# A change to a kernel

A Trainium2 kernel in raw Bass. Each change is traced through the code before it is run; then its result is given, and at the end why.

## The inputs

From the reference program:

~~~python
kernel_name = 'mk_lm_tower_d1_tok_ids768_r4_78cf5c'
~~~

The reference program's inputs, by name, type and shape:

~~~text
x: int32 [8, 512]
L0_tok_quantum_params: float32 [8000, 3, 6, 2]
L0_tok_post_w: float32 [192, 6]
L0_tok_post_b: float32 [192]
L0_attn_W_qkv: float32 [192, 576]
L0_attn_b_qkv: float32 [576]
L0_ffn_Wg: float32 [192, 8]
L0_ffn_W1: float32 [8, 192, 384]
L0_ffn_b1: float32 [8, 384]
L0_ffn_W2: float32 [8, 384, 192]
L0_ffn_b2: float32 [8, 192]
~~~

## The kernel

This version passes the check below. Parts that the changes do not touch are left out, as marked.

~~~python
import itertools
import math
from contextlib import ExitStack
import numpy as np
import concourse.bass as bass
from concourse import mybir
ALU = mybir.AluOpType
ACT = mybir.ActivationFunctionType
AX = mybir.AxisListType
F32 = mybir.dt.float32
I32 = mybir.dt.int32
U32 = mybir.dt.uint32
BF16 = mybir.dt.bfloat16
QUBITS = 6
LAYERS = 3
ANGLES = LAYERS * QUBITS * 2
# ... lines 17 to 22 left out
CHUNK_BATCHES = (4, 4)
def build(nc, token_ids, angles, emb_two, emb_raw, qkv_w, gate_w, up_w, down_w, out):
    P = 128
    TOKENS = token_ids.shape[0] * token_ids.shape[1]
    BATCHES, SEQ = token_ids.shape
    D = qkv_w.shape[1] // 3
    D1 = D - P
    K1 = D1 + 1
    TILES = SEQ // P
    T = TOKENS // P
    E = gate_w.shape[1]
    HID = up_w.shape[1] // E
    HC = HID // P
    SCALE = 1.0 / math.sqrt(D)
    REGION = TOKENS + P
    STEP = 4
    BLOCKS = 2 * TOKENS // P + E - 1
    STEPS = -(-BLOCKS // STEP)
    ROWS = E * REGION + 2 * STEP * P
    HALF = BATCHES // 2
    ENDS = tuple(range(HALF, BATCHES + 1))
# ... lines 44 to 50 stand in the diff
    CHUNKS = len(CHUNK_BATCHES)
    LAST = [sum(CHUNK_BATCHES[:c + 1]) for c in range(CHUNKS)]
    TILE0 = [(LAST[c] - CHUNK_BATCHES[c]) * TILES for c in range(CHUNKS)]
    COUNT = [n * TILES for n in CHUNK_BATCHES]
    CT = max(COUNT)
# ... lines 56 to 60 left out
    FEATURE_BATCHES = (1, 3, 1, 3)
    FEATURE_LAST = [sum(FEATURE_BATCHES[:p + 1]) for p in range(len(FEATURE_BATCHES))]
    POWERS = CHUNK_BATCHES[0] - 1
    USED = ANGLES - QUBITS
    F = P // TILES
    PU = QUBITS + 1
    UNIT = 2 * QUBITS + 3
    GATE = UNIT + 1
    SHARE, DEST = UNIT + 1, UNIT + 2
# ... lines 70 to 75 stand in the diff
    ctx = ExitStack()
    with ctx:
        def sb(name, shape, dt=F32):
            return ctx.enter_context(nc.sbuf_tensor(name, shape, dt))
# ... lines 80 to 99 stand in the diff
        pair_b = table("pair_b", QUBITS - 2, 2, 3)
        pair_e = table("pair_e", QUBITS - 1, 9)
        pair_s = table("pair_s", QUBITS - 1, 2)
        pair_d = table("pair_d", QUBITS - 1, 3)
# ... lines 104 to 114 left out
        ev = sb("ev", [P, T, F])
        u = sb("u", [P, T, F])
        ident = sb("ident", [P, P])
        ones = sb("ones", [P, P])
        before_f = sb("before_f", [P, P])
        before = sb("before", [P, P], BF16)
        ones_b = sb("ones_b", [P, P], BF16)
# ... lines 122 to 125 left out
        gelu_ahead = sb("gelu_ahead", [P, 1])
# ... lines 127 to 140 left out
        m2 = sb("m2", [P, D])
        m2_sum = sb("m2_sum", [P, 1])
        m2_mean = sb("m2_mean", [P, 1])
        m2c = sb("m2c", [P, D + 1])
        mt0 = sb("mt0", [P, P])
# ... lines 146 to 152 stand in the diff
        form_w = sb("form_w", [P, 2, E, E])
        form_p = sb("form_p", [P, CT, 2, E, PU])
        form_s = sb("form_s", [P, CT, 2, E])
# ... lines 156 to 165 stand in the diff
        w_rep = sb("w_rep", [P, 2, TILES, TILES, F])
        var1_p = sb("var1_p", [P, CT, PU])
        var1_s = sb("var1_s", [P, CT])
        ve1 = sb("ve1", [P, CT])
# ... lines 170 to 178 left out
        at = sb("at", [P, P])
        t2 = sb("t2", [P, TILES, GATE + E])
# ... lines 181 to 195 left out
        both = sb("both", [P, BATCHES + 1, TILES + 1, E], BF16)
# ... lines 197 to 201 left out
        a2t = sb("a2t", [P, P])
        hres = sb("hres", [P, BATCHES, TILES * D])
        count_i = sb("count_i", [P, RUNS, E], I32)
# ... lines 205 to 207 left out
        bound = sb("bound", [P, 1 + RUNS * E])
        base = sb("base", [P, RUNS, E])
        skip = sb("skip", [P, 2, RUNS * E - 1])
        past = sb("past", [P, RUNS * E - 1])
# ... lines 212 to 222 stand in the diff
                    "p (k x) -> p k x", k=2)]
        bank_a = ctx.enter_context(nc.psum_tensor("bank_a", [P, TILES, 512], F32))
        bank_b = ctx.enter_context(nc.psum_tensor("bank_b", [P, 2, 512], F32))
        bank_c = ctx.enter_context(nc.psum_tensor("bank_c", [P, 512], F32))
        bank_d = ctx.enter_context(nc.psum_tensor("bank_d", [P, 512], F32))
# ... lines 228 to 265 left out
        up_copied = sem("up_copied")
# ... lines 267 to 276 left out
        max_done = sem("max_done")
        w_rep_done = sem("w_rep_done")
        queries_done = sem("queries_done")
        queries_copied = sem("queries_copied")
        st_done = sem("st_done")
        exp_done = sem("exp_done")
# ... lines 283 to 286 left out
        at_done = sem("at_done")
        at_copied = sem("at_copied")
        t2_done = sem("t2_done")
        t2_copied = sem("t2_copied")
# ... lines 291 to 297 left out
        gates_done = sem("gates_done")
        a2t_done = sem("a2t_done")
        a2t_copied = sem("a2t_copied")
        h2_done = sem("h2_done")
        h2_copied = sem("h2_copied")
        slot_done = sem("slot_done")
# ... lines 304 to 311 stand in the diff
        hid_done = sem("hid_done")
        gelu_done = sem("gelu_done")
        y_mm = sem("y_mm")
        y_done = sem("y_done")
        added = [sem(f"added{n}") for n in range(RESULTS)]
        landed = sem("landed")
        up_ready = sem("up_ready")
        sums_in = [sem(f"sums_in{n}") for n in range(SUMS)]
        sum_done = sem("sum_done")
# ... lines 321 to 326 stand in the diff
                    return min(2 * end * SEQ // P + E - 1, BLOCKS)
        def part_of(b):
            return [b < n for n in FEATURE_LAST].index(True)
        def part_tiles(p):
            c = [FEATURE_LAST[p] <= n for n in LAST].index(True)
            first = (FEATURE_LAST[p] - FEATURE_BATCHES[p]) * TILES
# ... lines 333 to 335 left out
        def of(entry, n):
            tensor, dims = entry
# ... lines 338 to 340 left out
        def angle(table, c, layer, gate):
            first = (2 * layer + gate) * QUBITS
# ... lines 343 to 351 left out
        def _(sp):
            sp.dma_start(ids[:, :, :], ids_view).then_inc(ids_in, 16)
            sp.dma_start(lift[:, :, :], emb_two).then_inc(small_in, 16)
            sp.dma_start(wqkv0[:, :], qkv_w[0:P, :]).then_inc(small_in, 16)
            sp.dma_start(wqkv1[:, :], qkv_w[P:D + 1, :]).then_inc(small_in, 16)
            sp.dma_start(raw[:, :], emb_raw).then_inc(small_in, 16)
            sp.dma_start(wg0[:, :], gate_w[0:P, :]).then_inc(small_in, 16)
            sp.dma_start(wg1[:, :], gate_w[P:D, :]).then_inc(small_in, 16)
            sp.dma_start(up0[:, :, :], up_w[0:P, :].rearrange("p (e h) -> p e h", e=E)).then_inc(up_in, 16)
            sp.dma_start(up1[0:K1, :, :], up_w[P:D + 1, :].rearrange("p (e h) -> p e h", e=E)).then_inc(up_in, 16)
            sp.wait_ge(ev_done, 1)
            sp.wait_ge(pads_ready, 2)
            for e in range(E):
                sp.dma_start(routed[e * REGION:(e + 1) * REGION, :].rearrange("(p n) f -> p n f", p=P),
                             pad_rows[:, :, :]).then_inc(pads_out, 16)
# ... lines 367 to 374 stand in the diff
                    sp.wait_ge(sum_done, b - SUMS + 1)
                sp.dma_start(expert_sums[b % SUMS], shares_view[b]).then_inc(sums_in[b % SUMS], 16)
# ... lines 377 to 386 stand in the diff
            sp.wait_ge(exp_done, 2 * BATCHES)
            sp.wait_ge(context_done, BATCHES)
            for b in range(BATCHES):
                sp.wait_ge(landed, blocks_until(b))
# ... lines 391 to 394 left out
            sp.wait_ge(h2_out, 16 * BATCHES)
        @block.gpsimd
        def _(pool):
            steps = [0]
            def step(instruction):
                steps[0] += 1
                instruction.then_inc(pool_step, 1)
            def join():
                pool.wait_ge(pool_step, steps[0])
# ... lines 404 to 406 left out
            pool.affine_select(out=ident[:, :], in_=ident[:, :], compare_op=ALU.not_equal, fill=1.0, base=0,
                               pattern=[[-1, P]], channel_multiplier=1).then_inc(ident_done, 1)
# ... lines 409 to 638 left out
        def _(dve):
            steps = [0]
            def step(instruction):
                steps[0] += 1
                instruction.then_inc(dve_step, 1)
            def join():
                dve.wait_ge(dve_step, steps[0])
# ... lines 646 to 891 left out
            def chain_ends(c):
                n = COUNT[c]
                c2, s2 = cos_of(c, 1, 0), sin_of(c, 1, 0)
                z, end, m = of(z_exp, n), of(ends, n), of(z_tmp, n)
                closed = of(chain, n)
                last = closed[:, 4]
# ... lines 898 to 926 left out
            step(dve.memset(ones_b[:, :], 1.0))
            step(dve.memset(own_row[:, :], 0.0))
            step(dve.memset(ends_of[:, 0, :], 0.0))
# ... lines 930 to 935 stand in the diff
            step(dve.tensor_scalar(own_row[:, 0:1], own[:, :], float(P), None, ALU.mult))
            step(dve.memset(both[:, 0, TILES, :], 0.0))
# ... lines 938 to 940 left out
            dve.memset(pad_rows[:, :, DEST:DEST + 1].bitcast(I32), 2 * TOKENS).then_inc(pads_ready, 2)
            dve.wait_ge(lifted_done, 1)
            dve.tensor_copy(lqk0[:, :, :], bank_a[:, 0:2, 0:P])
            dve.tensor_copy(lqk1[:, :, :], bank_a[0:D1, 0:2, P:2 * P]).then_inc(lifted_copied, 1)
# ... lines 945 to 965 left out
            def weights():
# ... lines 967 to 993 left out
            def features(p):
                c, first, last = part_tiles(p)
                n = last - first
                tiles = slice(first, last)
                own = slice(first - TILE0[c], last - TILE0[c])
# ... lines 999 to 1006 left out
            def row_max(b, h):
                dve.wait_ge(s_done, 2 * b + h + 1)
                dve.tensor_reduce(nmax[:, b % 2, 2 * h:2 * h + 2], bank_a[:, 0:2, :], AX.X, ALU.max, negate=True
                                  ).then_inc(max_done, 1)
            def spread_max(b):
                dve.wait_ge(max_done, 2 * b + 2)
# ... lines 1013 to 1016 left out
            def context(b):
                dve.wait_ge(pv_done, b + 1)
                pu = bank_c[:, 0:P].rearrange("p (j f) -> p j f", f=F)[:, :, 0:E]
                step(dve.reciprocal(rinv[:, :], pu[:, :, PU]))
                join()
                dve.tensor_tensor(ev[:, b * TILES:(b + 1) * TILES, PU:UNIT], pu,
                                  rinv[:, :].unsqueeze(2).to_broadcast([P, TILES, E]), ALU.mult).then_inc(pu_done, 1)
            def shares(b):
# ... lines 1025 to 1033 left out
                join()
                dve.tensor_tensor(ev[:, b * TILES:(b + 1) * TILES, GATE:GATE + E], shared[:, 0], shared[:, 1], ALU.add
                                  ).then_inc(gates_done, 1)
# ... lines 1037 to 1042 stand in the diff
                step(dve.tensor_reduce(slot_r[:, :, :], slot_e[:, :, :, :], AX.X, ALU.add))
                join()
# ... lines 1045 to 1052 stand in the diff
                                       ALU.mult))
                join()
                step(dve.tensor_reduce(var2_s[:, :], var2_p[:, :, :], AX.X, ALU.add))
# ... lines 1056 to 1219 left out
            row_max(6, 0)
            shares(3)
            context(4)
# ... lines 1223 to 1233 stand in the diff
                join()
                step(dve.tensor_copy(ends_of[:, 1:RUNS + 1, :], count_i[:, :, :]))
                step(dve.tensor_copy(cum[:, 0, 1:RUNS + 1, E // 2:], count_i[:, :, :]))
                join()
                pad = E // 2
                for n, shift in enumerate((1, 2, 4)):
                    step(dve.tensor_tensor(cum[:, 1 - n % 2, 1:RUNS + 1, pad:], cum[:, n % 2, 1:RUNS + 1, pad:],
                                           cum[:, n % 2, 1:RUNS + 1, pad - shift:pad + E - shift], ALU.add))
                    join()
                upto = cum[:, 1, :, pad:]
                step(dve.tensor_tensor(before_run[:, :, :], upto[:, 0:RUNS, E - 1:E].to_broadcast([P, RUNS, E]),
                                       upto[:, 0:RUNS, :], ALU.subtract))
                join()
                step(dve.tensor_tensor(bound[:, 1:].rearrange("p (r e) -> p r e", e=E), before_run[:, :, :],
                                       upto[:, 1:RUNS + 1, :], ALU.add))
                join()
                step(dve.tensor_tensor(base[:, :, :], ends_of[:, 0:RUNS, :],
                                       bound[:, 0:RUNS * E].rearrange("p (r e) -> p r e", e=E), ALU.subtract))
                step(dve.tensor_scalar(past[:, :], bound[:, 1:RUNS * E], own[:, 0:1], None, ALU.is_le))
                join()
                step(dve.scalar_tensor_tensor(base[:, :, :], base[:, :, :], float(P),
                                              exp_row[:, :].unsqueeze(1).to_broadcast([P, RUNS, E]), ALU.mult, ALU.add))
                join()
                flat = base[:, :, :].rearrange("p r e -> p (r e)")
                step(dve.tensor_tensor(skip[:, 0, :], flat[:, 1:RUNS * E], flat[:, 0:RUNS * E - 1], ALU.subtract))
                join()
                step(dve.tensor_tensor(passed_by[:, :, :], skip[:, :, :],
                                       past[:, :].unsqueeze(1).to_broadcast([P, 2, RUNS * E - 1]), ALU.mult))
# ... lines 1262 to 1268 stand in the diff
                context_and_root(i - 1)
                join()
                root_square()
# ... lines 1272 to 1282 stand in the diff
                half = TILES // 2 * D
                for k in range(2):
                    for x in (slice(0, half), slice(half, 2 * half)):
                        total = dve.tensor_tensor(hres[:, b, x], hres[:, b, x], expert_sums[b % SUMS][:, k, x], ALU.add)
                        if k == 0:
                            step(total)
                    if k == 0:
# ... lines 1290 to 1296 stand in the diff
                    first = dve.value_load(t_i[m:m + 1, 1:2], min_val=0, max_val=(E - 1) * WIDE)
# ... lines 1298 to 1304 stand in the diff
            for b in range(STEPS - ADDS_FROM, BATCHES):
                add_experts(b)
        @block.scalar
        def _(act):
            def trig(p):
                c, first, last = angle_tiles(p)
                own = slice(first - TILE0[c], last - TILE0[c])
# ... lines 1312 to 1315 left out
                act.activation(cosine[:, c % 2, :, own], folded[:, own, 0:USED].rearrange("p t f -> p f t"), ACT.Sin,
                               bias=half_pi[:, 0:1], scale=-1.0).then_inc(trig_done, 1)
            def up_copy(e):
                act.wait_ge(up_done, e + 1)
                act.copy(wide[:, e, HC * D:WIDE], bank_a[:, e % TILES, 0:HID]).then_inc(up_copied, 1)
            def keys_copy(b):
                act.wait_ge(keys_done, b + 1)
                act.copy(keys_t[:, b % 3, :], bank_d[:, :]).then_inc(keys_copied, 1)
            def wt_copy(b):
                act.wait_ge(wt_done, b + 1)
                act.copy(wt[:, b % 2, :], bank_a[:, 3, 0:P]).then_inc(wt_copied, 1)
            def queries_copy(b):
                act.wait_ge(queries_done, b + 1)
# ... lines 1329 to 1338 stand in the diff
                    act.wait_ge(context_done, b)
                act.activation(prob[:, 2 * h:2 * h + 2, :], bank_b[:, :, :], ACT.Exp).then_inc(exp_done, 1)
            def context_copy(b):
                act.wait_ge(context_done, b + 1)
# ... lines 1343 to 1350 stand in the diff
                    act.wait_ge(keys_done, b - 1)
                act.copy(u_rep[:, b % 2, :, :, 0:SHIFT + 1],
# ... lines 1353 to 1361 left out
            def gap_exponent(b):
                act.wait_ge(gap_done, b + 1)
                if b > 0:
                    act.wait_ge(gates_done, b)
                act.activation(gap_e[:, :], gap_2[:, :], ACT.Exp).then_inc(gap_exp, 1)
# ... lines 1367 to 1422 left out
            h2_copy(0, 1)
            wt_copy(6)
            keys_copy(6)
# ... lines 1426 to 1457 stand in the diff
                if m >= STEP:
                    act.wait_ge(y_mm, m - STEP + 1)
                act.activation(hid[:, n, :], bank_a[:, n, 0:HID], ACT.Gelu).then_inc(gelu_done, 1)
            def xt_copy(s):
# ... lines 1462 to 1464 left out
                act.copy(xt[:, 0, :], bank_d[:, 0:P]).then_inc(xt_copied, 1)
            def weighted(m):
                act.wait_ge(y_mm, m + 1)
# ... lines 1468 to 1478 stand in the diff
            for m in range(BLOCKS + 1):
# ... lines 1480 to 1489 stand in the diff
            pe.wait_ge(centered, 2)
            for i in range(2):
                pe.transpose(bank_b[:, i, 0:P], lift[:, i, 0:P], ident[:, :])
                mm = pe.transpose(bank_b[0:K1, i, P:2 * P], lift[:, i, P:D + 1], ident[:, :])
            mm.then_inc(lift_done, 1)
# ... lines 1495 to 1510 left out
            pe.transpose(bank_c[0:K1, P:2 * P], m2c[:, P:D + 1], ident[:, :]).then_inc(m2t_done, 1)
# ... lines 1512 to 1526 left out
            def flat(tensor, b):
                return tensor[:, b * TILES:(b + 1) * TILES, :].rearrange("p j f -> p (j f)")
# ... lines 1529 to 1547 left out
            def queries(b):
                pe.wait_ge(w_spread, b + 1)
                pe.wait_ge(w_rep_done, b + 1)
                if b + 1 in CHUNK_START:
                    pe.wait_ge(queries_copied, b)
                else:
                    pe.wait_ge(keys_copied, min(b + 2, BATCHES))
                for j in range(TILES):
                    mm = pe.transpose(bank_d[:, j * P:(j + 1) * P],
                                      w_rep[:, b % 2, j, :, :].rearrange("p g f -> p (g f)"), ident[:, :])
                mm.then_inc(queries_done, 1)
            def both_scores(bt, bs, h):
# ... lines 1560 to 1570 left out
                for n in range(2):
                    if 0 <= bt < BATCHES:
                        k = 2 * h + n
                        r = slice(k * F, (k + 1) * F)
                        mm = pe.matmul(bank_b[:, n, :], keys_t[r, bt % 3, k * P:(k + 1) * P], queries_t[r, :],
                                       start=True, stop=True)
                        if n == 1:
                            mm.then_inc(st_done, 1)
                    if 0 <= bs < BATCHES:
                        j = 2 * (1 - h) + n
                        r = slice(j * F, (j + 1) * F)
                        mm = pe.matmul(bank_a[:, n, :], wt[r, bs % 2, :], keys_t[r, bs % 3, :], start=True, stop=True)
                        if n == 1:
                            mm.then_inc(s_done, 1)
            def context(b):
                pe.wait_ge(exp_done, 2 * b + 2)
                if b > 0:
                    pe.wait_ge(pu_done, b)
                if b >= 2:
                    pe.wait_ge(rank_read, b if b in CHUNK_START else b - 1)
                for k in range(TILES):
                    for j in range(TILES):
                        mm = pe.matmul(bank_c[j * F:(j + 1) * F, 0:P], u[:, b * TILES + k, :],
                                       prob[:, k, j * P:(j + 1) * P], start=(k == 0), stop=(k == TILES - 1),
                                       skip_group_check=True)
                mm.then_inc(context_done, 1)
            def merged(b):
                pe.wait_ge(context_copied, b + 1)
                pe.transpose(bank_c[:, 0:P], context_t[:, :], ident[:, :]).then_inc(pv_done, 1)
            def a_transpose(b):
# ... lines 1601 to 1612 stand in the diff
                pe.wait_ge(mask_done, b + 1)
# ... lines 1614 to 1619 stand in the diff
                          both[:, b, TILES:TILES + 1, :].to_broadcast([P, TILES, E]), start=False, stop=False,
                          skip_group_check=True)
                for j in range(1, TILES):
                    mm = pe.matmul(bank_c[:, at_col + j * E:at_col + TILES * E], ones_b[:, :],
                                   both[:, b, 0:TILES - j, :].rearrange("p j e -> p (j e)"), start=False,
                                   stop=(j == TILES - 1), skip_group_check=True)
                mm.then_inc(rank_done, 1)
            def a2_transpose(b):
                pe.wait_ge(gates_done, b + 1)
                pe.wait_ge(wt_copied, min(b + 6, BATCHES))
                if b > 0:
                    pe.wait_ge(h2_copied, 2 * b)
                pe.transpose(bank_a[:, 3, 0:P], flat(ev, b), ident[:, :]).then_inc(a2t_done, 1)
            def residual(b, h):
                pe.wait_ge(a2t_copied, b + 1)
                pe.wait_ge(t2_copied, b + 4 if b + 4 in CHUNK_START else min(b + 3, BATCHES))
                pe.wait_ge(wt_copied, min(b + 6, BATCHES))
                if 2 * b + h > 0:
                    pe.wait_ge(h2_copied, 2 * b + h)
                for n in range(2):
# ... lines 1640 to 1651 stand in the diff
                    queries(i)
                if i >= 1:
                    context(i - 1)
# ... lines 1655 to 1696 left out
            residual(0, 1)
            factor(6)
            keys(6)
# ... lines 1700 to 1734 stand in the diff
                else:
# ... lines 1736 to 1775 stand in the diff
    from concourse.bass_utils import run_bass_kernel_spmd
    x = np.ascontiguousarray(x)
# ... lines 1778 to 1780 left out
    tiles = x.shape[1] // 128
    wide = 128 // tiles
# ... lines 1783 to 1808 left out
    for name in arrays:
        arrays[name] = np.ascontiguousarray(arrays[name])
        aps.append(nc.dram_tensor(name, arrays[name].shape, mybir.dt.from_np(arrays[name].dtype),
                                  kind="ExternalInput").ap())
# ... lines 1813 to 1816 left out
~~~

## The check

Each version is built for the chip and then run in the instruction-level simulator with its race detector on. The run must end, and the outputs must be finite and agree with the reference within bounds. A version can fail by a data race, a semaphore race, a deadlock, NaN or inf, wrong values, a read of memory that it has not written, or a refusal by the build. The simulator fills memory that was never written with NaN and refuses most reads of bytes that still belong to an earlier tile.

## Change 1, to the kernel above

~~~diff
--- before.py
+++ after.py
@@ -44,7 +44,10 @@
     RUNS = len(ENDS) + 1
     EARLY = (2 * HALF * SEQ - E * (P - 1)) // P // STEP * STEP
     SUMS = 3
-    RESULTS = 8
+    RESULTS = 24
+    EARLY_STEPS = EARLY // STEP
+    TAIL_FIRST = 2 * STEP
+    TAIL_PIECES = 3 * (BATCHES - HALF) - 1
     LAG = 4
     ADDS_FROM = (2 * HALF * SEQ // P + E) // STEP + 4
     WIDE = HC * D + HID
@@ -70,6 +73,7 @@
     SHIFT = QUBITS + 2
     routed = nc.dram_tensor("routed", (ROWS, F), F32, kind="Internal").ap()
     shares_out = nc.dram_tensor("shares_out", (2 * TOKENS, D), F32, kind="Internal").ap()
+    up_rows = nc.dram_tensor("up_rows", (E * F, HID), F32, kind="Internal").ap()
     shares_view = shares_out.rearrange("(k b p j) d -> b p k (j d)", k=2, b=BATCHES, j=TILES)
     ids_view = token_ids.rearrange("b (p j) -> p b j", j=TILES)
     out_view = out.rearrange("b (p j) d -> b p (j d)", j=TILES)
@@ -80,20 +84,28 @@
         def sem(name):
             return ctx.enter_context(nc.semaphore(name))
         ids = sb("ids", [P, BATCHES, TILES], I32)
-        theta_all = sb("theta_all", [P, T, ANGLES])
+        circuit = sb("circuit", [P, T * ANGLES + 4 * USED * CT + QUBITS * (8 + 16) * CT + 32 * CT])
+        circuit_room = [circuit[:, :], 0]
+        def behind(room, pattern, **sizes):
+            size = int(np.prod(list(sizes.values())))
+            room[1] += size
+            return room[0][:, room[1] - size:room[1]].rearrange(pattern, **sizes)
+        theta_all = behind(circuit_room, "p (t a) -> p t a", t=T, a=ANGLES)
         angle_stages = sb("angle_stages", [P, 3, CT, ANGLES])
         turns, turned, folded = [angle_stages[:, i] for i in range(3)]
-        sine = sb("sine", [P, 2, USED, CT])
-        cosine = sb("cosine", [P, 2, USED, CT])
+        sine = behind(circuit_room, "p (c a t) -> p c a t", c=2, a=USED, t=CT)
+        cosine = behind(circuit_room, "p (c a t) -> p c a t", c=2, a=USED, t=CT)
         half_pi = sb("half_pi", [P, 1])
         def table(name, *dims):
             return sb(name, [P, int(np.prod(dims)) * CT]), dims
-        bloch = table("bloch", QUBITS, 8)
+        def circuit_table(*dims):
+            return behind(circuit_room, "p (x) -> p x", x=int(np.prod(dims)) * CT), dims
+        bloch = circuit_table(QUBITS, 8)
         turn = table("turn", QUBITS, 3)
         turn_s = table("turn_s", QUBITS)
         step_m = table("step_m", QUBITS - 2, 8)
-        chain = table("chain", QUBITS, 16)
-        chain_q = table("chain_q", 4, 2, 2, 2)
+        chain = circuit_table(QUBITS, 16)
+        chain_q = circuit_table(4, 2, 2, 2)
         ends = table("ends", 6)
         tails = table("tails", 6)
         parity = table("parity", QUBITS - 1, 2)
@@ -146,7 +158,7 @@
         mt1 = sb("mt1", [K1, P])
         own_i = sb("own_i", [P, 1], I32)
         own = sb("own", [P, 1])
-        own_row = sb("own_row", [P, 2])
+        own_row = sb("own_row", [P, 3])
         exp_row = sb("exp_row", [P, E])
         var2_w = sb("var2_w", [P, TILES, GATE + E])
         form_d = sb("form_d", [F, 2, E, E])
@@ -156,10 +168,6 @@
         up_room = [up0[:, :, :].rearrange("p e h -> p (e h)"), 0]
         up_room_1 = [up1[:, :, :].rearrange("p e h -> p (e h)"), 0]
         angle_room = [angle_stages[:, :, :, :].rearrange("p a t f -> p (a t f)"), 0]
-        def behind(room, pattern, **sizes):
-            size = int(np.prod(list(sizes.values())))
-            room[1] += size
-            return room[0][:, room[1] - size:room[1]].rearrange(pattern, **sizes)
         wide = sb("wide", [P, E, WIDE])
         wide_flat = wide[:, :, :].rearrange("p e x -> p (e x)")
         u_rep = sb("u_rep", [P, 2, TILES, TILES, F])
@@ -212,11 +220,20 @@
         passed_by = sb("passed_by", [P, 2, RUNS * E - 1])
         t_sum = sb("t_sum", [P, 2])
         t_i = sb("t_i", [P, 2], I32)
+        early_i = sb("early_i", [P, E], I32)
+        early_cum = sb("early_cum", [P, 2, E // 2 + E])
+        early_skip = sb("early_skip", [P, 3, E - 1])
+        early_past = sb("early_past", [P, E - 1])
+        early_by = sb("early_by", [P, 3, E - 1])
+        early_sum = sb("early_sum", [P, 3])
+        t_early = sb("t_early", [P, 3], I32)
         xt = sb("xt", [P, 1, P])
         xb = behind(up_room, "p (m f) -> p m f", m=BLOCKS, f=F)
         up_now = behind(up_room, "p (r h) -> p r h", r=2, h=HID)
-        y = behind(up_room_1, "p (n d) -> p n d", n=RESULTS, d=D)
+        expert_room = [circuit[:, :], 0]
+        y = behind(expert_room, "p (n d) -> p n d", n=RESULTS, d=D)
         hid = behind(up_room_1, "p (n h) -> p n h", n=STEP, h=HID)
+        up_early = [behind(up_room_1 if s < 4 else expert_room, "p (h) -> p h", h=HID) for s in range(EARLY_STEPS)]
         expert_sums = [prob[:, :, :].rearrange("p j s -> p (j s)")[:, 0:2 * TILES * D].rearrange("p (k x) -> p k x", k=2),
                 behind(angle_room, "p (k x) -> p k x", k=2, x=TILES * D),
                 form_p[:, :, :, :, :].rearrange("p t i e f -> p (t i e f)")[:, 0:2 * TILES * D].rearrange(
@@ -304,8 +321,10 @@
         scattered_early = sem("scattered_early")
         scattered_late = sem("scattered_late")
         h2_out = sem("h2_out")
-        count_done = sem("count_done")
         table_done = sem("table_done")
+        early_done = sem("early_done")
+        up_out = sem("up_out")
+        early_up_in = [sem(f"early_up_in{s}") for s in range(EARLY_STEPS)]
         block_in = [sem(f"block_in{s}") for s in range(STEPS)]
         xt_done = sem("xt_done")
         xt_copied = sem("xt_copied")
@@ -321,6 +340,15 @@
         passed = sem("passed")
         def blocks_of(s):
             return range(s * STEP, min(s * STEP + STEP, BLOCKS))
+        def table_of(m):
+            return t_early if m < EARLY else t_i
+        def tail_piece(m):
+            k = 2 * ((m - TAIL_FIRST) // STEP) + m % STEP
+            return k + 1 if m >= TAIL_FIRST and m % STEP < 2 and k < TAIL_PIECES else None
+        def tail_issued(m):
+            done = [tail_piece(n) for n in range(m) if tail_piece(n) is not None]
+            turned = HALF + 1 + len([k for k in done if k % 3 == 0])
+            return turned, 2 * HALF + len(done) - (turned - HALF - 1)
         def blocks_until(b):
             for end in ENDS:
                 if b < end:
@@ -367,8 +395,15 @@
             sp.dma_start(routed[E * REGION:ROWS, :].rearrange("(p n) f -> p n f", p=P),
                          pad_rows[:, 0:2 * STEP, :]).then_inc(pads_out, 16)
             sp.dma_start(wide[:, :, 0:HC * D], down_w.rearrange("p (e x) -> p e x", e=E)).then_inc(down_in, 16)
+            sp.wait_ge(up_copied, E)
+            sp.dma_start(up_rows.rearrange("(e f) h -> f e h", f=F), wide[0:F, :, HC * D:WIDE]).then_inc(up_out, 16)
+            def load_up(m):
+                row = sp.value_load(t_early[m:m + 1, 2:3], min_val=0, max_val=(E - 1) * F)
+                n = m % STEP
+                sp.dma_start(up_early[m // STEP][n * F:(n + 1) * F, :], up_rows[bass.ds(row, F), :]
+                             ).then_inc(early_up_in[m // STEP], 16)
             def load_block(m):
-                row = sp.value_load(t_i[m:m + 1, 0:1], min_val=0, max_val=ROWS - P)
+                row = sp.value_load(table_of(m)[m:m + 1, 0:1], min_val=0, max_val=ROWS - P)
                 sp.dma_start(xb[:, m, :], routed[bass.ds(row, P), :]).then_inc(block_in[m // STEP], 16)
             def load_sums(b):
                 if b >= SUMS:
@@ -377,10 +412,15 @@
             def store(b):
                 sp.wait_ge(sum_done, b + 1)
                 sp.dma_start(out_view[b], hres[:, b, :]).then_inc(h2_out, 16)
+            sp.wait_ge(early_done, 1)
+            sp.wait_ge(up_out, 16)
+            sp.wait_ge(scattered_early, 16 * 2 * TILES * HALF)
+            for s in range(EARLY_STEPS):
+                for m in blocks_of(s):
+                    load_block(m)
+                for m in blocks_of(s):
+                    load_up(m)
             sp.wait_ge(table_done, 1)
-            sp.wait_ge(scattered_early, 16 * 2 * TILES * HALF)
-            for m in range(EARLY):
-                load_block(m)
             sp.wait_ge(scattered_late, 16 * 2 * TILES * (BATCHES - HALF))
             for m in range(EARLY, BLOCKS):
                 load_block(m)
@@ -930,6 +970,9 @@
             step(dve.memset(cum[:, :, :, :], 0.0))
             step(dve.memset(bound[:, 0:1], 0.0))
             step(dve.memset(skip[:, 1, :], float(WIDE)))
+            step(dve.memset(early_cum[:, :, :], 0.0))
+            step(dve.memset(early_skip[:, 1, :], float(WIDE)))
+            step(dve.memset(early_skip[:, 2, :], float(F)))
             step(dve.tensor_copy(own[:, :], own_i[:, :]))
             join()
             step(dve.memset(skip[:, 1, E - 1:RUNS * E - 1:E], float(-(E - 1) * WIDE)))
@@ -1037,6 +1080,9 @@
             def slots(b):
                 dve.wait_ge(rank_done, b + 1)
                 rank = bank_c[:, P:P + TILES * E].rearrange("p (j e) -> p j e", e=E)
+                if b == HALF - 1:
+                    step(dve.tensor_copy(early_i[:, :], bank_c[:, P + TILES * E:P + TILES * E + E]))
+                    join()
                 dve.tensor_tensor(slot_e[:, :, :, :], mask[:, b % 2],
                                   rank.unsqueeze(1).to_broadcast([P, 2, TILES, E]), ALU.mult).then_inc(rank_read, 1)
                 dve.wait_ge(rank_read, b + 1)
@@ -1045,8 +1091,9 @@
                 dve.scalar_tensor_tensor(slot[:, b], choice[:, b % 2], float(REGION), slot_r[:, :, :],
                                          ALU.mult, ALU.add).then_inc(slot_done, 1)
             def variance2(b):
+                gram_bank = bank_d[:, :] if b == BATCHES - 1 else bank_a[:, 2, :]
                 dve.wait_ge(t2_done, b + 1)
-                dve.tensor_copy(t2[:, :, :], bank_a[:, 2, 2 * P:2 * P + TILES * (GATE + E)].rearrange("p (j f) -> p j f", j=TILES)
+                dve.tensor_copy(t2[:, :, :], gram_bank[:, 2 * P:2 * P + TILES * (GATE + E)].rearrange("p (j f) -> p j f", j=TILES)
                                 ).then_inc(t2_copied, 1)
                 dve.wait_ge(t2_copied, b + 1)
                 step(dve.tensor_tensor(var2_p[:, :, :], t2[:, :, 0:GATE], ev[:, b * TILES:(b + 1) * TILES, 0:GATE],
@@ -1223,11 +1270,31 @@
             row_max(6, 1)
             spread_max(6)
             row_max(7, 0)
+            def early_table():
+                pad = E // 2
+                step(dve.tensor_scalar(early_i[:, :], early_i[:, :], 7, None, ALU.arith_shift_right))
+                join()
+                step(dve.tensor_copy(early_cum[:, 0, pad:], early_i[:, :]))
+                step(dve.tensor_scalar(early_skip[:, 0, :], early_i[:, 0:E - 1], float(-P), float(REGION), ALU.mult, ALU.add))
+                join()
+                for n, shift in enumerate((1, 2, 4)):
+                    step(dve.tensor_tensor(early_cum[:, 1 - n % 2, pad:], early_cum[:, n % 2, pad:],
+                                           early_cum[:, n % 2, pad - shift:pad + E - shift], ALU.add))
+                    join()
+                step(dve.tensor_scalar(early_past[:, :], early_cum[:, 1, pad:pad + E - 1], own[:, 0:1], None, ALU.is_le))
+                join()
+                step(dve.tensor_tensor(early_by[:, :, :], early_skip[:, :, :],
+                                       early_past[:, :].unsqueeze(1).to_broadcast([P, 3, E - 1]), ALU.mult))
+                join()
+                step(dve.tensor_reduce(early_sum[:, :], early_by[:, :, :], AX.X, ALU.add))
+                join()
+                dve.tensor_tensor(t_early[:, :], early_sum[:, :], own_row[:, :], ALU.add).then_inc(early_done, 1)
             def block_table():
                 last = len(ENDS) * E
-                dve.wait_ge(count_done, 1)
-                step(dve.tensor_copy(count_i[:, 0, :], bank_a[:, 0, 0:E]))
-                step(dve.tensor_scalar(count_i[:, 1:RUNS, :], bank_a[:, 0, 0:last].rearrange("p (n e) -> p n e", e=E),
+                first = P + TILES * E
+                counted = bank_c[:, first:first + last]
+                step(dve.tensor_copy(count_i[:, 0, :], counted[:, 0:E]))
+                step(dve.tensor_scalar(count_i[:, 1:RUNS, :], counted.rearrange("p (n e) -> p n e", e=E),
                                        float(P - 1), None, ALU.add))
                 join()
                 step(dve.tensor_scalar(count_i[:, :, :], count_i[:, :, :], 7, None, ALU.arith_shift_right))
@@ -1262,7 +1329,7 @@
                 join()
                 step(dve.tensor_reduce(t_sum[:, :], passed_by[:, :, :], AX.X, ALU.add))
                 join()
-                dve.tensor_tensor(t_i[:, :], t_sum[:, :], own_row[:, :], ALU.add).then_inc(table_done, 1)
+                dve.tensor_tensor(t_i[:, :], t_sum[:, :], own_row[:, 0:2], ALU.add).then_inc(table_done, 1)
             for i in range(LAST[0] + 2, BATCHES + 2):
                 variance2(i - 2)
                 route_and_root(i - 2)
@@ -1272,11 +1339,13 @@
                 join()
                 slots_and_root(i - 2)
                 normed(i - 2)
+                if i == BATCHES + 1:
+                    block_table()
                 shares(i - 2)
                 if i + 1 < BATCHES:
                     row_max(i + 1, 1)
                     spread_max(i + 1)
-            block_table()
+                    early_table()
             def add_experts(b):
                 dve.wait_ge(h2_copied, 2 * b + 2)
                 dve.wait_ge(sums_in[b % SUMS], 16 * (b // SUMS + 1))
@@ -1290,7 +1359,7 @@
                         join()
                 total.then_inc(sum_done, 1)
             def expert_up(s):
-                if s >= 2:
+                if s >= EARLY_STEPS + 2:
                     dve.wait_ge(hid_done, s - 1)
                 for n, m in enumerate(blocks_of(s)):
                     r = slice(n * F, (n + 1) * F)
@@ -1298,7 +1367,7 @@
                     copied = dve.tensor_copy(up_now[r, s % 2, :], wide_flat[r, bass.ds(first + HC * D, HID)])
                 copied.then_inc(up_ready, 1)
             dve.wait_ge(table_done, 1)
-            for s in range(STEPS):
+            for s in range(EARLY_STEPS, STEPS):
                 expert_up(s)
                 if s >= ADDS_FROM:
                     add_experts(s - ADDS_FROM)
@@ -1329,10 +1398,10 @@
                 act.copy(queries_t[:, :], bank_d[:, :]).then_inc(queries_copied, 1)
             def at_copy(b):
                 act.wait_ge(at_done, b + 1)
-                act.copy(at[:, :], bank_a[:, 2, 0:P]).then_inc(at_copied, 1)
+                act.copy(at[:, :], bank_d[:, 0:P] if b == BATCHES - 1 else bank_a[:, 2, 0:P]).then_inc(at_copied, 1)
             def a2t_copy(b):
                 act.wait_ge(a2t_done, b + 1)
-                act.copy(a2t[:, :], bank_a[:, 3, 0:P]).then_inc(a2t_copied, 1)
+                act.copy(a2t[:, :], bank_d[:, 0:P] if b > HALF else bank_a[:, 3, 0:P]).then_inc(a2t_copied, 1)
             def softmax(b, h):
                 act.wait_ge(st_done, 2 * b + h + 1)
                 if b > 0:
@@ -1343,8 +1412,12 @@
                 act.copy(context_t[:, :], bank_c[:, 0:P]).then_inc(context_copied, 1)
             def h2_copy(b, h):
                 act.wait_ge(h2_done, 2 * b + h + 1)
-                act.copy(hres[:, b, 2 * h * D:2 * (h + 1) * D].rearrange("p (n d) -> p n d", n=2),
-                         bank_a[:, 2:4, 0:D]).then_inc(h2_copied, 1)
+                rows_of = hres[:, b, 2 * h * D:2 * (h + 1) * D]
+                if b >= HALF:
+                    act.copy(rows_of[:, 0:D], bank_d[:, P:P + D])
+                    act.copy(rows_of[:, D:2 * D], bank_c[:, 0:D]).then_inc(h2_copied, 1)
+                else:
+                    act.copy(rows_of.rearrange("p (n d) -> p n d", n=2), bank_a[:, 2:4, 0:D]).then_inc(h2_copied, 1)
             def spread_u(b):
                 act.wait_ge(u_done, part_of(b) + 1)
                 if b >= 2:
@@ -1426,32 +1499,24 @@
             softmax(4, 1)
             gap_exponent(3)
             a2t_copy(1)
-            for i in range(LAST[0] + 1, BATCHES + 3):
-                if i < BATCHES:
-                    queries_copy(i)
-                if i <= BATCHES:
-                    context_copy(i - 1)
+            for i in range(LAST[0] + 1, BATCHES):
+                queries_copy(i)
+                context_copy(i - 1)
                 h2_copy(i - 4, 0)
                 if i < BATCHES - 2:
                     spread_u(i + 2)
                 if i + 1 < BATCHES:
                     spread_w(i + 1)
-                if i < BATCHES:
-                    softmax(i, 0)
+                softmax(i, 0)
                 h2_copy(i - 4, 1)
                 if i + 2 < BATCHES:
                     wt_copy(i + 2)
                     keys_copy(i + 2)
-                if i <= BATCHES:
-                    at_copy(i - 1)
-                if LAST[0] + 1 < i < BATCHES + 1:
+                at_copy(i - 1)
+                if LAST[0] + 1 < i:
                     gap_exponent(i - 2)
-                if i < BATCHES:
-                    softmax(i, 1)
-                if i < BATCHES + 2:
-                    a2t_copy(i - 3)
-                if i == BATCHES + 1:
-                    gap_exponent(i - 2)
+                softmax(i, 1)
+                a2t_copy(i - 3)
             def gelu(m):
                 s, n = divmod(m, STEP)
                 act.wait_ge(hid_done, s + 1)
@@ -1468,11 +1533,18 @@
                 if m >= RESULTS:
                     act.wait_ge(landed, m - RESULTS + 1)
                 act.mul(y[:, m % RESULTS, :], bank_b[:, m % 2, 0:D], xb[:, m, SHARE:SHARE + 1]).then_inc(y_done, 1)
-            a2t_copy(BATCHES - 1)
-            h2_copy(BATCHES - 1, 0)
-            h2_copy(BATCHES - 1, 1)
-            act.activation(gelu_ahead[:, :], half_pi[:, 0:1], ACT.Gelu)
+            def tail_copy(m):
+                k = tail_piece(m)
+                if k is not None:
+                    b, part = HALF + k // 3, k % 3
+                    if part == 0:
+                        a2t_copy(b)
+                    else:
+                        h2_copy(b, part - 1)
             xt_copy(0)
+            context_copy(BATCHES - 1)
+            at_copy(BATCHES - 1)
+            gap_exponent(BATCHES - 2)
             for m in range(STEP - 1):
                 gelu(m)
             xt_copy(1)
@@ -1480,10 +1552,13 @@
                 s, n = divmod(m, STEP)
                 if m > 0:
                     weighted(m - 1)
+                    tail_copy(m - 1)
                 if m + STEP - 1 < BLOCKS:
                     gelu(m + STEP - 1)
                 if n == STEP - 1 and s + 2 < STEPS:
                     xt_copy(s + 2)
+                if m == 2:
+                    gap_exponent(BATCHES - 1)
         @block.tensor
         def _(pe):
             pe.wait_ge(ident_done, 1)
@@ -1601,12 +1676,17 @@
                 pe.wait_ge(pu_done, b + 1)
                 if b > 0:
                     pe.wait_ge(t2_copied, b)
+                if b == BATCHES - 1:
+                    pe.wait_ge(xt_copied, 1)
+                    pe.transpose(bank_d[:, 0:P], flat(ev, b), ident[:, :]).then_inc(at_done, 1)
+                    return
                 if b >= 3 and b + 1 not in CHUNK_START:
                     pe.wait_ge(h2_copied, 2 * (b - 2))
                 pe.transpose(bank_a[:, 2, 0:P], flat(ev, b), ident[:, :]).then_inc(at_done, 1)
             def gram(b):
                 pe.wait_ge(at_copied, b + 1)
-                pe.matmul(bank_a[:, 2, 2 * P:2 * P + TILES * (GATE + E)], at[:, :],
+                gram_bank = bank_d[:, :] if b == BATCHES - 1 else bank_a[:, 2, :]
+                pe.matmul(gram_bank[:, 2 * P:2 * P + TILES * (GATE + E)], at[:, :],
                           var2_w[:, :, :].rearrange("p j f -> p (j f)"), start=True, stop=True).then_inc(t2_done, 1)
             def ranks(b):
                 pe.wait_ge(const_done, 1)
@@ -1614,6 +1694,14 @@
                 pe.wait_ge(t2_copied, b + 1)
                 pe.wait_ge(pu_done, b + 1 if b + 1 in CHUNK_START else min(b + 2, BATCHES))
                 at_col = P
+                count_col = P + TILES * E
+                if b == HALF - 1:
+                    pe.matmul(bank_c[:, count_col:count_col + E], ones_b[:, :], both[:, HALF, TILES, :], start=True,
+                              stop=True, skip_group_check=True)
+                if b == BATCHES - 1:
+                    for n, end in enumerate(ENDS):
+                        pe.matmul(bank_c[:, count_col + n * E:count_col + (n + 1) * E], ones_b[:, :],
+                                  both[:, end, TILES, :], start=True, stop=True, skip_group_check=True)
                 pe.matmul(bank_c[:, at_col:at_col + TILES * E], before[:, :],
                           both[:, b, 0:TILES, :].rearrange("p j e -> p (j e)"), start=True, stop=False, skip_group_check=True)
                 pe.matmul(bank_c[:, at_col:at_col + TILES * E], ones_b[:, :],
@@ -1640,12 +1728,29 @@
                     r = slice((2 * h + n) * F, (2 * h + n + 1) * F)
                     mm = pe.matmul(bank_a[:, 2 + n, 0:D], a2t[r, :], m2[r, :], start=True, stop=True)
                 mm.then_inc(h2_done, 1)
-            def counts():
-                pe.wait_ge(max_done, 2 * BATCHES)
-                for n, b in enumerate(ENDS):
-                    mm = pe.matmul(bank_a[:, 0, n * E:(n + 1) * E], ones_b[:, :], both[:, b, TILES, :], start=True,
-                                   stop=True)
-                mm.then_inc(count_done, 1)
+            def late_a2_transpose(b, m):
+                pe.wait_ge(gates_done, b + 1)
+                pe.wait_ge(xt_copied, m // STEP + 2)
+                pe.wait_ge(h2_copied, 2 * b)
+                pe.transpose(bank_d[:, 0:P], flat(ev, b), ident[:, :]).then_inc(a2t_done, 1)
+            def late_residual(b, h, m):
+                pe.wait_ge(table_done, 1)
+                pe.wait_ge(a2t_copied, b + 1)
+                pe.wait_ge(xt_copied, m // STEP + 2)
+                pe.wait_ge(h2_copied, 2 * b + h)
+                for n in range(2):
+                    r = slice((2 * h + n) * F, (2 * h + n + 1) * F)
+                    into = bank_c[:, 0:D] if n else bank_d[:, P:P + D]
+                    mm = pe.matmul(into, a2t[r, :], m2[r, :], start=True, stop=True)
+                mm.then_inc(h2_done, 1)
+            def tail(m):
+                k = tail_piece(m)
+                if k is not None:
+                    b, part = HALF + k // 3, k % 3
+                    if part == 0:
+                        late_a2_transpose(b, m)
+                    else:
+                        late_residual(b, part - 1, m)
             pe.wait_ge(weights_done, 3)
             for i in range(-2, LAST[0] - 2):
                 if i >= 0:
@@ -1700,35 +1805,36 @@
             both_scores(4, 6, 1)
             ranks(3)
             a2_transpose(1)
-            for i in range(LAST[0] + 1, BATCHES + 3):
-                if i < BATCHES:
-                    queries(i)
-                if i <= BATCHES:
-                    context(i - 1)
+            for i in range(LAST[0] + 1, BATCHES):
+                queries(i)
+                context(i - 1)
                 residual(i - 4, 0)
                 both_scores(i, i + 1, 0)
                 residual(i - 4, 1)
-                if i <= BATCHES:
-                    merged(i - 1)
+                merged(i - 1)
                 if i + 2 < BATCHES:
                     factor(i + 2)
                     keys(i + 2)
-                if i <= BATCHES:
-                    a_transpose(i - 1)
-                if LAST[0] + 1 < i < BATCHES + 2:
+                a_transpose(i - 1)
+                if LAST[0] + 1 < i:
                     ranks(i - 2)
-                if i == BATCHES + 1:
-                    counts()
                 both_scores(i, i + 2, 1)
-                if i <= BATCHES:
-                    gram(i - 1)
+                gram(i - 1)
                 a2_transpose(i - 3)
             def first_of(m):
-                return pe.value_load(t_i[m:m + 1, 1:2], min_val=0, max_val=(E - 1) * WIDE)
+                return pe.value_load(table_of(m)[m:m + 1, 1:2], min_val=0, max_val=(E - 1) * WIDE)
             def block_transpose(s):
                 pe.wait_ge(block_in[s], 16 * len(blocks_of(s)))
+                if s == 0:
+                    pe.wait_ge(queries_copied, BATCHES)
                 if s > 0:
                     pe.wait_ge(xt_copied, s)
+                if s == 1:
+                    pe.wait_ge(t2_copied, BATCHES)
+                if s >= 2:
+                    turned, summed = tail_issued((s - 2) * STEP + 2)
+                    pe.wait_ge(a2t_copied, turned)
+                    pe.wait_ge(h2_copied, summed)
                 if len(blocks_of(s)) < STEP:
                     pe.transpose(bank_d[0:len(blocks_of(s)) * F, 0:P],
                                  xb[:, s * STEP:BLOCKS, :].rearrange("p n f -> p (n f)"), ident[:, :]).then_inc(xt_done, 1)
@@ -1736,40 +1842,59 @@
                     pe.transpose(bank_d[:, 0:P], xb[:, s * STEP:(s + 1) * STEP, :].rearrange("p n f -> p (n f)"),
                                  ident[:, :]).then_inc(xt_done, 1)
             def up_proj(s):
-                pe.wait_ge(up_ready, s + 1)
+                if s < EARLY_STEPS:
+                    weights = up_early[s]
+                    pe.wait_ge(early_up_in[s], 16 * STEP)
+                else:
+                    weights = up_now[:, s % 2, :]
+                    pe.wait_ge(up_ready, s - EARLY_STEPS + 1)
                 pe.wait_ge(xt_copied, s + 1)
+                if s == 0:
+                    pe.wait_ge(max_done, 2 * BATCHES)
+                    pe.wait_ge(t2_copied, BATCHES - 1)
+                    pe.wait_ge(a2t_copied, HALF + 1)
+                    pe.wait_ge(h2_copied, 2 * HALF)
                 if s > 0:
                     pe.wait_ge(gelu_done, s * STEP)
                 for c in range(HC):
                     for n in range(len(blocks_of(s))):
                         r = slice(n * F, (n + 1) * F)
-                        mm = pe.matmul(bank_a[:, n, c * P:(c + 1) * P], up_now[r, s % 2, c * P:(c + 1) * P], xt[r, 0, :],
+                        mm = pe.matmul(bank_a[:, n, c * P:(c + 1) * P], weights[r, c * P:(c + 1) * P], xt[r, 0, :],
                                        start=True, stop=True)
                 mm.then_inc(hid_done, 1)
             def down_proj(m):
                 first = first_of(m)
                 pe.wait_ge(gelu_done, m + 1)
+                if m == 0:
+                    pe.wait_ge(exp_done, 2 * BATCHES)
                 if m >= 2:
                     pe.wait_ge(y_done, m - 1)
                 for c in range(HC):
                     mm = pe.matmul(bank_b[:, m % 2, 0:D], hid[:, m % STEP, c * P:(c + 1) * P],
                                    wide_flat[:, bass.ds(first + c * D, D)], start=(c == 0), stop=(c == HC - 1))
                 mm.then_inc(y_mm, 1)
-            residual(BATCHES - 1, 0)
-            residual(BATCHES - 1, 1)
-            pe.wait_ge(table_done, 1)
+            pe.wait_ge(early_done, 1)
             pe.wait_ge(down_in, 16)
-            pe.wait_ge(h2_copied, 2 * BATCHES)
             block_transpose(0)
+            context(BATCHES - 1)
             up_proj(0)
+            merged(BATCHES - 1)
+            a_transpose(BATCHES - 1)
+            ranks(BATCHES - 2)
+            gram(BATCHES - 1)
             block_transpose(1)
             for m in range(BLOCKS):
                 s, n = divmod(m, STEP)
+                if m == EARLY:
+                    pe.wait_ge(table_done, 1)
                 down_proj(m)
                 if n == 0 and s + 1 < STEPS:
                     up_proj(s + 1)
+                if m == 1:
+                    ranks(BATCHES - 1)
                 if n == 2 and s + 2 < STEPS:
                     block_transpose(s + 2)
+                tail(m)
 def kernel(x, L0_tok_quantum_params, L0_tok_post_w, L0_tok_post_b, L0_attn_W_qkv, L0_attn_b_qkv, L0_ffn_Wg,
            L0_ffn_W1, L0_ffn_b1, L0_ffn_W2, L0_ffn_b2):
     import concourse.bacc as bacc
~~~

### Trace

1. Hunks in order.
 - Constants: RESULTS 8 to 24; EARLY_STEPS, TAIL_FIRST and TAIL_PIECES appear.
 - DRAM `up_rows` is added.
 - `circuit` becomes one tensor that holds theta_all, sine, cosine, bloch, chain and chain_q.
 - `own_row` gains a third column, and `behind` moves up.
 - `early_*` tables are added; `y` moves to `expert_room` over `circuit`; `up_early` lies in up_room_1 and `expert_room`.
 - Semaphores: count_done goes; early_done, up_out and early_up_in come.
 - Helpers: table_of, tail_piece, tail_issued.
 - SP: stores `up_rows`, then loads early blocks and weights before table_done.
 - DVE: memsets, an early_i copy in slots(3), a bank choice in variance2, early_table, an earlier block_table, and expert_up from step 6.
 - ACT: new bank choices, a loop ending at i=7, and tail copies.
 - PE: counts in `bank_c`, batch 7 through `bank_d`, late residuals between down projections.

2. Numbers. `bank_a` has TILES banks and matmul rows use F=P/TILES at quadrants, so TILES=4, F=32, SEQ=512. BATCHES=8 and the shifts 1, 2, 4 give E=8. Then T=32, CT=16, BLOCKS=71, STEPS=18, EARLY=(4096-1016)//128//4*4=24, EARLY_STEPS=6, TAIL_PIECES=11.

3. Does `circuit` hold its parts? 1152+960+960+768+1536+512=5888 words, and the declared size is 1152+1920+2304+512=5888. `expert_room` takes 24·D+2·HID. The old views bound D at 216 (1728 words in angle_room for 8·D). D=192 with HID up to 512 gives at most 5632. up_room_1 is 4·HID for hid plus 4·HID for four early weights, exactly E·HID.

4. Could `y` or `up_early` overwrite live data? `load_up` follows `sp.wait_ge(early_done, 1)`, which DVE raises at i=6, after the printed features and contexts that consume the circuit tables. The up1 part also follows `sp.wait_ge(up_copied, E)`, so the projection has read up1. `weighted(0)` follows y_mm, which descends from early_done. Any Pool reader lies in left-out lines.

5. Is early_table right? early_i is copied from columns 160 to 168 of `bank_c` in slots(3), before `rank_read` lets PE reuse the bank. Floor by 7 bits, three scan passes 0→1→0→1, final buffer 1, pads zeroed by memset. Row = own·128 + Σ past·(REGION−128·count): block m of expert e lands at e·REGION plus its local offset. Column 1 steps WIDE and column 2 steps F, with own_row[:,1:3] zero. At least 24 full blocks exist, so all m<24 are valid, and run 0 of the full table gives the same order. early_table runs once, since i+1<8 holds only for i=6.

6. Do the count matmuls disturb the rank group? They are start=True and come first in ranks(3) and ranks(7); the rank group's start=True follows. As the Trainium skill's PSUM page says, first_mm clears bits and not data, so finished counts survive. They read both[:, b+1, TILES, :] behind mask_done b+1; the writer of that row is left out.

7. Can the entry to the expert loop deadlock? PE: block_transpose(0) needs block_in[0], which rests on early_done and early scatters. early_done needs row_max(7,1), issued from both_scores(6,7,0) at PE i=6. context(7) needs exp_done 16, printed in ACT's i=7. up_proj(0) needs xt_copied 1, max_done 16, t2_copied 7 (variance2(6), DVE i=8, whose gram(6) was issued at PE i=7), a2t_copied 5 and h2_copied 8, all from ACT i=7. Next, merged(7) needs context_copy(7), after xt_copy(0) on ACT. These close.

8. block_transpose(1) waits t2_copied 8, hence DVE i=9. DVE i=8 needs ranks(6), already issued, and gap_exponent(6), before the gelus on ACT. ranks(7) at m=1 waits mask_done 8 from DVE i=9. gap_exponent(7) at ACT m=2 waits gates_done 7, from i=8. No cycle.

9. `up_proj(0)` waits for old readers of `bank_a`: row maxima, batches up to 6 of t2, a2 transposes through batch 4, h2 through batch 3. Batch 7 uses `bank_d`: a_transpose waits xt_copied 1, gram waits at_copied 8, block_transpose(1) waits t2_copied 8. down_proj(0) waits exp_done 16 for `bank_b`.

10. Tail pieces: m=8→1, 9→2, 12→3, 13→4, 16→5, 17→6, 20→7, 21→8, 24→9, 25→10, 28→11. Piece 0 is a2_transpose(4) at PE i=7. At m=8, late_residual(4,0) waits table_done, a2t_copied 5, xt_copied 4 (block_transpose(3) was issued at m=6) and h2_copied 8. `bank_c` columns 0:D overrun ranks and counts, which table_done shows as read.

11. block_transpose(4) at m=10 waits h2_copied 10. ACT does tail_copy(9) in trip 10 after weighted(9), whose y_mm 10 precedes tail(9) on PE. Middle: m=13 needs a2t_copied 6; tail_copy(12) follows weighted(12), y_mm 13 already raised. m=17 needs h2_copied 12, from tail_copy(16). Last: m=28 is residual(7,1), and block_transpose(9) at m=30 waits h2_copied 16.

12. Is the first of h2_copy's two ACT copies covered? Only the second increments. ScalarE is strict FIFO per the Trainium skill's PSUM page, which gives order of issue; the kernel already signals several same-engine copies on the last one in expert_up. That step leans on in-order completion, which that page does not spell out for ScalarE. The consumers are the PE overwrite and DVE add_experts, both long after.

13. expert_up begins at s=6; slots 0 and 1 are fresh, and s=8 waits hid_done 7, that is up_proj(6). up_proj(6) waits up_ready 1. Counts agree. early_up_in[s] reaches 64 from four DMAs and is waited for in full. up_rows is read after up_out 16. weighted(24) waits landed 1; the Pool lines are left out.

14. Forecast: no printed line yields a fault. The riskiest access is late_residual's write over `bank_c` ranks and counts, closed by `pe.wait_ge(table_done, 1)`; the residual doubt is the unseen order of mask_done against the running totals. A pass is expected.

Verdict before the run: it passes the check (chance of passing: 77 in 100).

### Result

The version passed the check. It also gave the right result on a Trainium2 chip.

## Why change 1 passed

A near version failed with a data race:

~~~text
PsumBankConflict: PSUM bank conflict (core 0): PE WRITE(bank_d) and the earlier PE WRITE(bank_d) both use PSUM bank 7, partitions 0-31, and nothing orders them: the earlier instruction is PE instruction #451 and engine PE is only synchronized with PE instructions through #435. PSUM collision: two Tensor Engine matmuls from different row tiles (stationary operands at SBUF partitions 0 and 32, tiling mode 32x128) write the same PSUM bank quadrant (partitions 0-127 and 0-127) without ordering. The PE array runs different row tiles of one tiling mode concurrently; on trn2 this is NRT error 1004 (PSUM_COLLISION) at 4 or more fp32 columns per matmul and silently wrong sums at 1-2 columns.
[cut]
~~~

From that version to this one:

~~~diff
--- before.py
+++ after.py
@@ -47,5 +47,5 @@
     RESULTS = 24
     EARLY_STEPS = EARLY // STEP
-    TAIL_FIRST = STEP
+    TAIL_FIRST = 2 * STEP
     TAIL_PIECES = 3 * (BATCHES - HALF) - 1
     LAG = 4
@@ -1415,5 +1415,6 @@
                 rows_of = hres[:, b, 2 * h * D:2 * (h + 1) * D]
                 if b >= HALF:
-                    act.copy(rows_of, bank_d[:, P:P + 2 * D]).then_inc(h2_copied, 1)
+                    act.copy(rows_of[:, 0:D], bank_d[:, P:P + D])
+                    act.copy(rows_of[:, D:2 * D], bank_c[:, 0:D]).then_inc(h2_copied, 1)
                 else:
                     act.copy(rows_of.rearrange("p (n d) -> p n d", n=2), bank_a[:, 2:4, 0:D]).then_inc(h2_copied, 1)
@@ -1734,4 +1735,5 @@
                 pe.transpose(bank_d[:, 0:P], flat(ev, b), ident[:, :]).then_inc(a2t_done, 1)
             def late_residual(b, h, m):
+                pe.wait_ge(table_done, 1)
                 pe.wait_ge(a2t_copied, b + 1)
                 pe.wait_ge(xt_copied, m // STEP + 2)
@@ -1739,5 +1741,6 @@
                 for n in range(2):
                     r = slice((2 * h + n) * F, (2 * h + n + 1) * F)
-                    mm = pe.matmul(bank_d[:, P + n * D:P + (n + 1) * D], a2t[r, :], m2[r, :], start=True, stop=True)
+                    into = bank_c[:, 0:D] if n else bank_d[:, P:P + D]
+                    mm = pe.matmul(into, a2t[r, :], m2[r, :], start=True, stop=True)
                 mm.then_inc(h2_done, 1)
             def tail(m):
~~~

The easiest place to break is `late_residual`. Its two matmuls take `a2t[r, :]` at partitions 0 and 32 (`h` = 0) or 64 and 96 (`h` = 1). Those start partitions put them in different row tiles of the array, and they are back to back with no wait between them. The rule comes from the message and from the Trainium skill's PSUM page: different row tiles may not write one bank and quadrant at once, and disjoint columns do not help.

The line that keeps it right is `into = bank_c[:, 0:D] if n else bank_d[:, P:P + D]`. The near version wrote both products to `bank_d`. Its message names two PE writes to `bank_d`, bank 7, with stationary operands at partitions 0 and 32 and tiling mode 32x128. That fits the `h` = 0 pair: the message names the earlier write only as #451, but among the lines that differ only `late_residual` writes `bank_d` from row tiles.

Using `bank_c` creates a new hazard: its columns held ranks and counts. `pe.wait_ge(table_done, 1)` closes it, because DVE runs `slots_and_root(i - 2)` and then `block_table()`, which read them, before that increment. The next call is held by `pe.wait_ge(h2_copied, 2 * b + h)`, and `h2_copy` now reads both banks.

`up_proj` also uses several row tiles, but gives each `n` its own bank, `bank_a[:, n, ...]`.

The trace in hindsight. The forecast was right. Step 10 came nearest: it followed `late_residual` into `bank_c` and closed the overwrite with `table_done`. No step asked whether the two row tiles share a bank, which is the risk the near version met.
Step 6, "They read both[:, b+1, TILES, :]", is false for `ranks(7)`: it reads five totals, 4 to 8.
Step 12, "both long after", is false for the PE overwrite: piece 2 at `m` = 9 follows piece 1 at `m` = 8, one down projection later, directly on `h2_copied`.
Step 4, "contexts that consume the circuit tables", is false of the printed code: the `context` functions read `bank_c`, `rinv`, `u` and `prob`, none of which lies in `circuit`, and the calls of `features` are not printed.
Step 3 guesses D = 192 and HID up to 512. Steps 4, 6, 13 and 14 lean on left-out lines. The simulator pass and the correct chip run settle those doubts for this program as run.

To carry over. When back-to-back matmuls whose stationary operands start at different 32-partition rows are moved to a new PSUM destination, check that each row tile has its own bank, and that the earlier contents of any bank borrowed for this have been read behind a wait.
